# A change to a kernel

A Trainium2 kernel in raw Bass. Each change is traced through the code before it is run; then its result is given, and at the end why.

## The inputs

From the reference program:

~~~python
kernel_name = 'mk_conv_preact_d2_conv_nchw64_2e1203'
~~~

The reference program's inputs, by name, type and shape:

~~~text
x: float32 [8, 64, 256, 256]
L0_conv_weights1: float32 [64, 64, 32, 32]
L0_conv_weights2: float32 [64, 64, 32, 32]
L1_conv_Wq: float32 [64, 64]
L1_conv_bq: float32 [64]
L1_conv_Wk: float32 [64, 64]
L1_conv_bk: float32 [64]
L1_conv_Wv: float32 [64, 64]
L1_conv_bv: float32 [64]
L1_conv_Wo: float32 [8, 64]
L1_conv_bo: float32 [8]
~~~

## The kernel

This version passes the check below. Parts that the changes do not touch are left out, as marked.

~~~python
from contextlib import ExitStack
import concourse.bass as bass
import numpy as np
from concourse import mybir
F32 = mybir.dt.float32
I32 = mybir.dt.int32
U32 = mybir.dt.uint32
ALU = mybir.AluOpType
ACT = mybir.ActivationFunctionType
AX = mybir.AxisListType
P = 128
B, C, H, W = 8, 64, 256, 256
MODES = 32
KH = 2 * MODES
R = 4
GP = 512
J = GP // P
GROUPS = H * W // GP
GROUP_BITS = GROUPS.bit_length() - 1
NG = J * R
SEG = GROUPS // 4
TURN = 8
RX = 8
RR = 4
RP = 4
EPS = 1e-5
CA = C + 1
QO = CA + 2 * R
LAST = TURN - 1
HELPED = NG - 2
EARLY = J - 1
SPREAD = TURN - 1
PIECES = 4
RW = 4
STEPS = 4
VG = 8
C_DR = 0
C_DC = C_DR + 2 * KH
C_DH = C_DC + 2 * MODES
C_DW = C_DH + 2 * P
C_ID = C_DW + W
C_GX = C_ID + P
C_GY = C_GX + NG
C_GM = C_GY + GROUPS + TURN
C_SUM = C_GM + P
C_END = C_SUM + 3 * C - 1
# ... lines 47 to 51 left out
    def weight(k, n):
        return np.where((k == 0) | (k == n - 1), 1.0, 2.0)
    def cosine(a, b, n):
        return np.cos(np.pi * ((a * b) % (2 * (n - 1))) / (n - 1))
# ... lines 56 to 75 left out
def batches(eng, body):
    body(0, 0)
    with eng.Fori(0, (B - 2) // 2) as i:
        body(2 * i + 1, 1)
        body(2 * i + 2, 0)
    body(B - 1, 1)
def slots(eng, body, first=False, last=False, count=SEG):
    turns = count // TURN
    lo, hi = (1 if first else 0), (turns - 1 if last else turns)
    if first:
        for u in range(TURN):
            body(u, u)
    with eng.Fori(lo, hi) as t:
        for u in range(TURN):
            body(TURN * t + u, u)
    if last:
        for u in range(TURN):
            body(TURN * (turns - 1) + u, u)
def uses(s, u, ring):
    return (s - u) // TURN * (TURN // ring) + u // ring + 1
def buffer_of(u):
    return RR if u == LAST else u % RR
def buffer_uses(G, u):
    v = buffer_of(u)
    turns = (G - u) // TURN
    return 2 * turns + u // RR + 1 if v < RR - 1 else turns + 1
def cut(i, piece=0, pieces=1):
    a, b = P * i // SPREAD, P * (i + 1) // SPREAD
    return a + (b - a) * piece // pieces
def units_of(s):
    m, t = divmod(s, SEG // 2)
    first = SEG // 2 * m
    if t < 2:
        return ()
    return (first + 2 * (t - 2), first + 2 * (t - 2) + 1) if t < 4 else (first + t,)
def loads_of(s):
    early = {0: (0, 1), 1: (2, 3), 2: (), 3: (4, 5), 4: (6,), 5: (7,),
             16: (18,), 17: (19,), 18: (), 19: (20, 21), 20: (22,), 21: (23,)}
    return early[s] if s in early else (s + 2,) if s + 2 < SEG else ()
def is_end(s):
    return isinstance(s, int) and s == SEG
def reached(s, lag):
    return not isinstance(s, int) or s >= lag
def value(eng, v):
    return v if isinstance(v, int) else eng.to_reg(v)
def at_least(eng, sem, value):
    if isinstance(value, int) and value <= 0:
        return
    eng.wait_ge(sem, value)
def spectral_conv_and_sampled_attention(nc, x, w1, w2, Wq, bq, Wk, bk, Wv, bv, Wo, bo, consts, out):
    ctx = ExitStack()
    with ctx:
        def sb(name, shape, dt=F32):
            return ctx.enter_context(nc.sbuf_tensor(name, shape, dt))
        def sem(name):
            return ctx.enter_context(nc.semaphore(name))
        def sems(name, n):
            return [sem(f"{name}{i}") for i in range(n)]
        x1 = nc.dram_tensor("x1", (B * GROUPS, C, GP), F32, kind="Internal").ap()
        tab = [nc.dram_tensor(f"x1_rows{i}", (H * W, C), F32, kind="Internal").ap() for i in range(2)]
# ... lines 136 to 151 left out
        wob = sb("wob", [2 * R, C + 1])
        woT = sb("woT", [C + 1, 2 * R])
        waug = sb("waug", [CA, 3 * C + 2 * R])
        norm = sb("norm", [C + 1, C + 1])
        wv = sb("wv", [CA, 2, C])
        qkT = sb("qkT", [C, 2 * CA])
        yT = sb("yT", [CA, GP])
        wqo = sb("wqo", [C + 1, 2, QO])
        xg = sb("xg", [C + 1, RX, GP])
        qs = sb("qs", [P, RR, J * CA])
        idx = sb("idx", [P, RR, NG], U32)
        pos = sb("pos", [P, 2, NG])
        posi = sb("posi", [P, 2, NG], I32)
        posr = sb("posr", [P, 2, NG])
        above = sb("above", [P, 2, NG])
        rows = sb("rows", [P, RR + 1, NG, CA])
        xe = sb("xe", [C + 1, GP])
        pose = sb("pose", [P, 2, 2])
        posei = sb("posei", [P, 2, 2], I32)
# ... lines 171 to 185 left out
        V = xd[0:MODES, :, :, :].rearrange("m a g f -> m (a g f)").rearrange("m (o h k) -> m o h k", o=C, h=2)
# ... lines 187 to 201 left out
        def bank(name):
            return ctx.enter_context(nc.psum_tensor(name, [P, 512], F32))
        ps_qo = [bank("ps_qo0"), bank("ps_qo1")]
        ps_y = bank("ps_y")
        ps_m = bank("ps_m")
        off_early = ps_qo[0][:, J * QO:J * QO + 2 * R]
        idx_early = ps_qo[1][0:2, J * QO:J * QO + P]
        ps_a = bank("ps_a")
        ps_b = [bank(f"ps_b{i}") for i in range(3)]
        PM_SUM, PM_GS, PM_MB, PM_W = 0, 4, 64, 128
        PM_QT = PM_W + 2 * C + 2 * R
        PM_QK = PM_QT + 2 * CA
        q = ps_a[:, 0:J * CA]
        attn = ps_a[:, J * CA:J * CA + NG]
        consts_loaded = sem("consts_loaded")
        weights_loaded = sem("weights_loaded")
        memsets_done = sem("memsets_done")
        w_transposed = sem("w_transposed")
        w_copied = sem("w_copied")
        xg_loaded = sems("xg_loaded", RX)
        qo_ready = sem("qo_ready")
        q_copied = sem("q_copied")
        pos_step = sem("pos_step")
        idx_ready = sem("idx_ready")
        gathered = [sems(f"gathered{u}_", 2) for u in range(RR + 1)]
        xe_loaded = sem("xe_loaded")
        early_step = sem("early_step")
        idxe_ready = sem("idxe_ready")
        idxt_ready = sem("idxt_ready")
        rows_from_sp = sem("rows_from_sp")
        rows_from_act = sem("rows_from_act")
        prod_done = sem("prod_done")
        score_ready = sem("score_ready")
        attn_ready = sem("attn_ready")
        q_staged = sem("q_staged")
        y_turned = sem("y_turned")
        y_kept = sem("y_kept")
        qk_ready = sem("qk_ready")
        qk_done = sem("qk_done")
        pv_done = sem("pv_done")
        y_summed = sem("y_summed")
        y_ready = sem("y_ready")
        out_ready = sem("out_ready")
        out_stored = sems("out_stored", RX)
# ... lines 246 to 277 left out
        STAT_STEPS = 11
        def lead(eng):
            eng.wait_ge(consts_loaded, 16)
        def table_complete(eng, b):
            stored = value(eng, 16 * (SEG // 2) * (b + 1))
            lead(eng)
            for k in range(2):
                eng.wait_ge(rows_stored[k], stored)
        def take_rows(eng, engine, which, landed, G, u, par, piece=0, pieces=1):
            if u == 0:
                return
            if piece == 0:
                ready, used = value(eng, (G - u) // TURN + 1), value(eng, G - u)
                lead(eng)
                eng.wait_ge(idxt_ready, ready)
                at_least(eng, pv_done, used)
            a, b = cut(u - 1, piece, pieces), cut(u - 1, piece + 1, pieces)
            _, picked = nc.values_load_multi_w_load_instructions(
                idxt[which:which + 1, a:b], engines=[engine], min_val=0, max_val=H * W - 1,
                skip_runtime_bounds_check_because="the positions are clamped to the image")
            for k, pixel in enumerate(picked):
                p = a + k
                eng.dma_start(rows[p:p + 1, RR, HELPED + which, 0:C], tab[par][bass.ds(pixel, 1), :]).then_inc(landed, 16)
        def load_weights(eng, n, k, halves):
            m, o = k // (SEG // 2), 4 * (k % (SEG // 2))
            used = value(eng, SEG * n + k - RW + 1)
            lead(eng)
            at_least(eng, mixed, used)
            for half in halves:
                eng.dma_start(wm[C * half:C * (half + 1), k % RW, :, :],
                              w_modes[half][:, o:o + 4, GP * m:GP * (m + 1)]).then_inc(wm_loaded[k % RW], 16)
        block = ctx.enter_context(nc.Block())
        @block.sync
        def _(sp):
# ... lines 312 to 317 left out
            def load_planes(n, s, u, again):
                k = 2 * SEG * n + SEG * again + s
                used, read = value(sp, k - RP + 1), value(sp, SEG * n + (SEG if again else s - RP + 1))
                lead(sp)
                at_least(sp, xa_used, used)
                at_least(sp, rowdct_done, read)
                sp.dma_start(xa[:, u % RP, :, :], x_planes[bass.ds(C * n + 2 * s, 2), :, :].rearrange("i p f -> p i f")
                             ).then_inc(xa_loaded[u % RP], 16)
            def load_mixing(n, s, halves=(0, 1)):
                for k in loads_of(s):
                    load_weights(sp, n, k, halves)
            def load_groups(n, s, u):
                at_least(sp, rows_ready, 2 * (SEG * n + s) - 2)
                sp.dma_start(xd[:, u % 2, 0:2, :],
                             x1[bass.ds(GROUPS * n + 4 * s, 4), :, :].rearrange("(i h) c f -> (h c) i f", h=2)
                             ).then_inc(xd_loaded[u % 2], 16)
            def x1_complete(n):
                for k in range(2):
                    sp.wait_ge(x1_stored[k], 16 * (SEG // 2) * (n + 1))
            def load_x1(G, u):
                at_least(sp, out_stored[u], 16 * (uses(G, u, RX) - 1))
                sp.dma_start(xg[0:C, u, :], x1[bass.ds(G, 1), :, :].rearrange("g c f -> c (g f)")
                             ).then_inc(xg_loaded[u], 16)
            def load_early(G):
                read = value(sp, G - TURN + 1)
                lead(sp)
                at_least(sp, qo_ready, read)
                sp.dma_start(xe[0:C, :], x1[bass.ds(G + LAST, 1), :, :].rearrange("g c f -> c (g f)")
                             ).then_inc(xe_loaded, 16)
            def store_out(G, u):
                ready = value(sp, G + 1)
                lead(sp)
                sp.wait_ge(out_ready, ready)
                b, s = G >> GROUP_BITS, G & (GROUPS - 1)
                if not isinstance(G, int):
                    b = b.with_bounds(max_val=B - 1)
                sp.dma_start(out_v[bass.ds(b, 1), :, bass.ds(s, 1), :].rearrange("b c s f -> c (b s f)"),
                             xg[0:C, u, :]).then_inc(out_stored[u], 16)
            def store_and_load(G, u, load=True):
                if not isinstance(G, int) or G >= 4:
                    store_out(G - 4, (u - 4) % TURN)
                if load:
                    load_x1(G + 2, (u + 2) % TURN)
                    if (u + 2) % TURN == 0:
                        load_early(G + 2)
# ... lines 363 to 370 left out
            slots(sp, lambda s, u: load_groups(0, s, u), first=True)
            def batch(b, par):
                n = b + 1
                G0 = GROUPS * b
                table_complete(sp, b)
                def help_gather(G, u):
                    take_rows(sp, mybir.EngineType.SP, 0, rows_from_sp, G, u, par)
                if isinstance(b, int) and b == B - 1:
                    def slot(s, u):
                        store_and_load(G0 + s, u, load=not (isinstance(s, int) and s >= GROUPS - 2))
                        help_gather(G0 + s, u)
                    slots(sp, slot, last=True, count=GROUPS)
                    return
                def slot_a(s, u):
                    store_and_load(G0 + s, u)
                    load_planes(n, s, u, 0)
                    help_gather(G0 + s, u)
                def slot_b(s, u):
                    store_and_load(G0 + SEG + s, u)
                    load_mixing(n, s)
                    help_gather(G0 + SEG + s, u)
                def slot_c(s, u):
                    store_and_load(G0 + 2 * SEG + s, u)
                    load_planes(n, s, u, 1)
                    help_gather(G0 + 2 * SEG + s, u)
                def slot_d(s, u):
                    store_and_load(G0 + 3 * SEG + s, u)
                    if isinstance(s, int) and s == 0:
                        x1_complete(n)
                    load_groups(n, s, u)
                    help_gather(G0 + 3 * SEG + s, u)
# ... lines 402 to 412 left out
        def _(pool):
            def gather(G, u, par):
                ready, used = value(pool, G + 1), value(pool, G - RR + 1)
                lead(pool)
                pool.wait_ge(idx_ready, ready)
                at_least(pool, pv_done, used)
                v = buffer_of(u)
                for k in range(HELPED if u == LAST else NG):
                    nc.gpsimd.indirect_dma_start(
                        out=rows[:, v, k, 0:C], out_offset=None, in_=tab[par],
                        in_offset=bass.IndirectOffsetOnAxis(ap=idx[:, u % RR, k:k + 1], axis=0),
                    ).then_inc(gathered[v][k * 2 // NG], 16)
            def batch(b, par):
                table_complete(pool, b)
                slots(pool, lambda s, u: gather(GROUPS * b + s, u, par),
                      first=isinstance(b, int) and b == 0, count=GROUPS)
            batches(pool, batch)
        @block.tensor
        def _(pe):
            mm_ = nc.tensor.matmul
            pe.wait_ge(consts_loaded, 16)
            def rowdct(n, s, u):
                k = SEG * n + s
                at_least(pe, t1_written, k - 1)
                at_least(pe, rows_copied, 2 * SEG * n)
                pe.wait_ge(xa_loaded[u % RP], 16 * (2 * SEG // RP * n + uses(s, u, RP)))
                T = ps_b[u % 2][:, 0:4 * KH].rearrange("w (v i k) -> w v i k", v=2, i=2)
                for v in range(2):
                    for i in range(2):
                        for j in range(2):
                            a = j * W + v * P
                            last = mm_(T[:, v, i, :], xa[:, u % RP, i, a:a + P], Dr[:, j, :], start=(j == 0), stop=(j == 1))
                last.then_inc(rowdct_done, 1)
# ... lines 446 to 464 left out
            def mix(n, k):
                scaled = value(pe, SEG * n + k + 1)
                lead(pe)
                pe.wait_ge(wm_scaled, scaled)
                m = k // (SEG // 2)
                for i in range(4):
                    o = 4 * (k % (SEG // 2)) + i
                    last = mm_(ps_b[1 + m][:, :], summing[:, C - 1 - o:3 * C - 1 - o], wm[:, k % RW, i, :],
                               start=(o == 0), stop=(o == C - 1))
                last.then_inc(mixed, 1)
            def modes_to_partitions(n):
# ... lines 476 to 478 left out
                for g in range(VG):
# ... lines 480 to 487 left out
                    last.then_inc(of_transposed, 1)
            def stage_b(n, s):
                if s % (SEG // 2) < 2:
                    coldct(n, 2 * (s // (SEG // 2)) + s % (SEG // 2))
                for k in units_of(s):
                    mix(n, k)
            def columns(n, s, u):
                k = SEG * n + s
                pe.wait_ge(v_staged, k + 1)
                at_least(pe, us_ready, k)
                mm_(ps_b[0][:, 0:W], Vs[:, :, :].rearrange("m i k -> m (i k)"), Dw, start=True, stop=True).then_inc(u_ready, 1)
            def planes(n, s, u):
                k = SEG * n + s
                pe.wait_ge(us_ready, k + 1)
                for i in range(2):
                    at_least(pe, x1_written, 2 * k - 1 + i)
                    h = slice(KH * i, KH * (i + 1))
                    for j in range(2):
                        last = mm_(ps_b[1 + i][:, W * j:W * (j + 1)], Dh[h, j, :], Us[h, u % 2, :], start=True, stop=True)
                    last.then_inc(plane_ready, 1)
            def stage_c(n, s, u):
                if not is_end(s):
                    columns(n, s, u)
                if reached(s, 1):
                    planes(n, s - 1, (u - 1) % TURN)
            def turn_rows(n, s, u):
                loaded = value(pe, 16 * (SEG // 2 * n + uses(s, u, 2)))
                lead(pe)
                pe.wait_ge(xd_loaded[u % 2], loaded)
                for half in range(2):
                    copied = value(pe, 2 * (SEG * n + s) + half - 1)
                    lead(pe)
                    at_least(pe, rows_copied, copied)
                    px = xd[:, u % 2, half, :].rearrange("c (p j) -> c j p", j=J)
                    for j in range(J):
                        last = nc.tensor.transpose(ps_b[half][:, P * j:P * (j + 1)], px[:, j, :], ident)
                    last.then_inc(rows_ready, 1)
            def statistic(f):
                pe.wait_ge(stat_step, STAT_STEPS * f + 5)
                for q in range(2):
                    last = mm_(ps_m[0:C, PM_SUM + q:PM_SUM + q + 1], st[:, C * q:C * (q + 1)], ones[:, 0:1],
                               start=True, stop=True)
                last.then_inc(sums_ready, 1)
                pe.wait_ge(stat_step, STAT_STEPS * f + 6)
                mm_(ps_m[:, PM_GS:PM_GS + 2], gmean, cs[:, :], start=True, stop=True).then_inc(sums_ready, 1)
            def spread_mean(n):
                pe.wait_ge(mean_spread, 2 * n + 1)
                mm_(ps_m[:, PM_MB:PM_MB + C], ones[0:C, :], meanc, start=True, stop=True).then_inc(mean_spread, 1)
            def normalised_weights(n):
                pe.wait_ge(norm_ready, 2 * (n + 1))
                mm_(ps_m[0:CA, PM_W:PM_QT], norm[:, :], waug[:, C:3 * C + 2 * R], start=True, stop=True)
                mm_(ps_m[0:C, PM_QT:PM_QT + CA], waug[:, 2 * C:3 * C], norm[:, :], start=True, stop=True)
                mm_(ps_m[0:C, PM_QT + CA:PM_QK], waug[:, 0:C], norm[:, :], start=True, stop=True).then_inc(wn_ready, 1)
                ready = value(pe, n + 1)
                lead(pe)
                pe.wait_ge(qk_ready, ready)
                mm_(ps_m[0:CA, PM_QK:PM_QK + CA], qkT[:, 0:CA], qkT[:, CA:2 * CA], start=True, stop=True)\
                    .then_inc(qk_done, 1)
            def front(G, u, par):
                at_least(pe, q_copied, G - 1)
                pe.wait_ge(xg_loaded[u], 16 * uses(G, u, RX))
                px = xg[:, u, :].rearrange("c (p j) -> c j p", j=J)
                for j in range(J):
                    last = mm_(ps_qo[u % 2][:, QO * j:QO * (j + 1)], px[:, j, :], wqo[:, par, :], start=True, stop=True)
                if u == 0:
                    loaded = value(pe, 2 * G + 16)
                    lead(pe)
                    pe.wait_ge(xe_loaded, loaded)
                    last = mm_(off_early, xe[:, :].rearrange("c (p j) -> c j p", j=J)[:, EARLY, :], wqo[:, par, CA:QO],
                               start=True, stop=True)
                if u == 1:
                    ready = value(pe, (G - 1) // TURN + 1)
                    lead(pe)
                    pe.wait_ge(idxe_ready, ready)
                    last = nc.tensor.transpose(idx_early, idxe[:, :], ident)
                last.then_inc(qo_ready, 1)
            def turn_sums(G):
                summed, written = value(pe, G + 1), value(pe, G)
                lead(pe)
                pe.wait_ge(y_summed, summed)
                at_least(pe, out_ready, written)
                for j in range(J):
                    last = nc.tensor.transpose(ps_y[0:CA, P * j:P * (j + 1)], ysum[:, j, :], ident)
                last.then_inc(y_turned, 1)
            def project(G, wpar):
                kept = value(pe, G + 1)
                lead(pe)
                pe.wait_ge(y_kept, kept)
                mm_(ps_y[0:C, :], wv[:, wpar, :], yT[:, :], start=True, stop=True).then_inc(y_ready, 1)
            slots(pe, lambda s, u: rowdct(0, s, u), first=True)
            pe.wait_ge(weights_loaded, 16 * 8)
# ... lines 579 to 593 left out
            statistic(1)
            normalised_weights(0)
            pe.wait_ge(wkvqo_ready, 3)
            front(0, 0, 0)
            slots(pe, lambda s, u: turn_rows(0, s, u), first=True)
            def batch(b, par):
                n = b + 1
                G0 = GROUPS * b
                first = isinstance(b, int) and b == 0
                def main(G, u, wpar=par, has_next=True, vpar=par):
                    if has_next:
                        front(G + 1, (u + 1) % TURN, wpar)
                    if not isinstance(G, int) or G >= 3:
                        project(G - 3, vpar)
                    if not isinstance(G, int) or G >= 2:
                        turn_sums(G - 2)
                if isinstance(b, int) and b == B - 1:
                    slots(pe, lambda s, u: main(G0 + s, u, has_next=not (isinstance(s, int) and s == GROUPS - 1),
                                                vpar=1 - par if isinstance(s, int) and s < 3 else par),
                          first=True, last=True, count=GROUPS)
                    return
                def slot_a(s, u):
                    main(G0 + s, u, vpar=1 - par if isinstance(s, int) and s < 3 else par)
                    rowdct(n, s, u)
                def slot_b(s, u):
                    main(G0 + SEG + s, u)
                    stage_b(n, s)
                def slot_c(s, u):
                    main(G0 + 2 * SEG + s, u)
                    stage_c(n, s, u)
                def slot_d(s, u):
                    main(G0 + 3 * SEG + s, u, 1 - par if isinstance(s, int) and s == SEG - 1 else par)
                    turn_rows(n, s, u)
                slots(pe, slot_a, first=True)
                statistic(2 * n)
                spread_mean(n)
                for s in range(SEG):
                    slot_b(s, s % TURN)
                modes_to_partitions(n)
                slots(pe, slot_c, first=True)
                stage_c(n, SEG, 0)
                statistic(2 * n + 1)
                normalised_weights(n)
# ... lines 637 to 647 left out
        def _(dve):
# ... lines 649 to 651 left out
            v_.memset(xe[C:C + 1, :], 1.0).then_inc(memsets_done, 1)
            v_.memset(rows[:, :, :, C:CA], 1.0).then_inc(memsets_done, 1)
            v_.memset(norm[C:C + 1, 0:C], 0.0).then_inc(memsets_done, 1)
            v_.memset(norm[C:C + 1, C:C + 1], 1.0).then_inc(memsets_done, 1)
# ... lines 656 to 661 left out
            def plane_statistics(n, s, phase, planes):
                for i in range(2):
                    last = v_.bn_stats(bn[:, bass.ds(2 * s + i, 1), :].rearrange("p c k -> p (c k)"), planes[:, i, :])
                    last.then_inc(bn_done, 1)
                return last
            def rowdct_statistics(n, s, u):
                dve.wait_ge(xa_loaded[u % RP], 16 * (2 * SEG // RP * n + uses(s, u, RP)))
                plane_statistics(n, s, 0, xa[:, u % RP, :, :])
                dve.wait_ge(bn_done, 4 * SEG * n + 2 * s + 2)
                dve.sem_inc(xa_used, 1)
            def scale_spectrum(n, t):
                dve.wait_ge(coldct_done, STEPS * n + t + 1)
                half = ps_b[0][:, GP // 2 * (t % 2):GP // 2 * (t % 2 + 1)]
                v_.tensor_scalar(half, half, rstd[:, 0:1], None, op0=ALU.mult).then_inc(xds_ready, 1)
            def scale_weights(n, k):
                dve.wait_ge(xds_ready, STEPS * n + 2 * (k // (SEG // 2)) + 2)
                dve.wait_ge(wm_loaded[k % RW], 32 * (SEG // RW * n + k // RW + 1))
                v_.tensor_tensor(wm[:, k % RW, :, :], wm[:, k % RW, :, :], ps_b[0][:, :].unsqueeze(1).broadcast_to([P, 4, GP]),
                                 op=ALU.mult).then_inc(wm_scaled, 1)
            def stage_b(n, s):
                if s % (SEG // 2) < 2:
                    scale_spectrum(n, 2 * (s // (SEG // 2)) + s % (SEG // 2))
                for k in units_of(s):
                    scale_weights(n, k)
            def add_planes(n, s, u):
                k = SEG * n + s
                dve.wait_ge(xa_loaded[u % RP], 16 * (2 * SEG // RP * n + SEG // RP + uses(s, u, RP)))
                at_least(dve, x1_stored[u % 2], 16 * (SEG // 2 * n + uses(s, u, 2) - 1))
                for i in range(2):
                    dve.wait_ge(plane_ready, 2 * k + 1 + i)
                    v_.tensor_tensor(x1o[:, u % 2, i, :], ps_b[1 + i][:, :], xa[:, u % RP, i, :], op=ALU.add)\
                        .then_inc(x1_written, 1)
                dve.wait_ge(x1_written, 2 * k + 2)
                dve.sem_inc(xa_used, 1)
                plane_statistics(n, s, 1, x1o[:, u % 2, :, :])
            def stage_c(n, s, u):
                if reached(s, 1):
                    add_planes(n, s - 1, (u - 1) % TURN)
            def keep_rows(n, s, u):
                at_least(dve, rows_stored[u % 2], 16 * (SEG // 2 * n + uses(s, u, 2) - 1))
                for half in range(2):
                    dve.wait_ge(rows_ready, 2 * (SEG * n + s) + half + 1)
                    v_.tensor_copy(xrows[:, u % 2, 2 * half:2 * half + 2, :].rearrange("p h (j c) -> p h j c", j=J),
                                   ps_b[half][:, :].rearrange("p (j h c) -> p h j c", j=J, h=2))\
                        .then_inc(rows_copied, 1)
            def statistic(n, phase):
                f = STAT_STEPS * (2 * n + phase)
                dve.wait_ge(bn_done, 2 * SEG * (2 * n + phase + 1))
                v_.tensor_tensor(msq[:, :, :], bnv[:, :, :, 1], bnv[:, :, :, 1], op=ALU.mult).then_inc(stat_step, 1)
                v_.tensor_tensor(st[:, 0:C], bnv[:, :, 0, 1], bnv[:, :, 1, 1], op=ALU.add).then_inc(stat_step, 1)
                v_.tensor_tensor(st[:, C:2 * C], bnv[:, :, 0, 2], bnv[:, :, 1, 2], op=ALU.add).then_inc(stat_step, 1)
                dve.wait_ge(stat_step, f + 3)
                v_.tensor_tensor(msqs[:, :], msq[:, :, 0], msq[:, :, 1], op=ALU.add).then_inc(stat_step, 1)
                dve.wait_ge(stat_step, f + 4)
                v_.scalar_tensor_tensor(out=st[:, C:2 * C], in0=msqs[:, :], scalar=float(GP // 2), in1=st[:, C:2 * C],
                                        op0=ALU.mult, op1=ALU.add).then_inc(stat_step, 1)
                dve.wait_ge(sums_ready, 2 * (2 * n + phase) + 1)
                v_.tensor_scalar(cs[:, 0:1], ps_m[0:C, PM_SUM:PM_SUM + 1], float(GP // 2), None, op0=ALU.mult)\
                    .then_inc(mean_raw, 1)
                v_.tensor_copy(cs[:, 1:2], ps_m[0:C, PM_SUM + 1:PM_SUM + 2]).then_inc(mean_raw, 1)
                dve.wait_ge(mean_raw, 2 * (2 * n + phase) + 2)
                dve.sem_inc(stat_step, 1)
                dve.wait_ge(sums_ready, 2 * (2 * n + phase) + 2)
                v_.tensor_copy(gs[:, :], ps_m[:, PM_GS:PM_GS + 2]).then_inc(stat_step, 1)
                dve.wait_ge(stat_step, f + 7)
                v_.tensor_tensor(mm[:, :], gs[:, 0:1], gs[:, 0:1], op=ALU.mult).then_inc(stat_step, 1)
                dve.wait_ge(stat_step, f + 8)
                v_.tensor_tensor(var[:, :], gs[:, 1:2], mm[:, :], op=ALU.subtract).then_inc(stat_step, 1)
                dve.wait_ge(stat_step, f + 9)
                v_.tensor_scalar(vare[:, :], var[:, :], 0.0, EPS, op0=ALU.max, op1=ALU.add).then_inc(stat_step, 1)
                dve.wait_ge(std_ready, 2 * n + phase + 1)
                v_.reciprocal(rstd[:, :], std[:, :]).then_inc(stat_step, 1)
                dve.wait_ge(stat_step, f + 11)
            def subtract_mean(n):
                v_.tensor_scalar(meanc, gmean[:, 0:C], cs[:, 0:1], None, op0=ALU.mult).then_inc(mean_spread, 1)
                dve.wait_ge(mean_spread, 2 * n + 2)
                dve.wait_ge(t1_written, SEG * (n + 1))
                for v in range(2):
                    v_.scalar_tensor_tensor(out=T1[:, v, 0, :], in0=ps_m[:, PM_MB:PM_MB + C], scalar=-2.0 * (H - 1),
                                            in1=T1[:, v, 0, :], op0=ALU.mult, op1=ALU.add).then_inc(t1_adjusted, 1)
            def normalisation(n):
                v_.tensor_scalar(norm[0:C, 0:C], ident[0:C, 0:C], rstd[0:C, 0:1], None, op0=ALU.mult)\
                    .then_inc(norm_ready, 1)
                v_.scalar_tensor_tensor(out=norm[0:C, C:C + 1], in0=gs[0:C, 0:1], scalar=-1.0, in1=rstd[0:C, :],
                                        op0=ALU.mult, op1=ALU.mult).then_inc(norm_ready, 1)
            def front(G, s, u):
                off = ps_qo[u % 2][:, 0:QO * J].rearrange("p (j q) -> p j q", j=J)[:, :, CA:QO]\
                    .rearrange("p j (r a) -> p j r a", a=2)
                px = pos[:, 0, :].rearrange("p (j r) -> p j r", j=J)
                py = pos[:, 1, :].rearrange("p (j r) -> p j r", j=J)
                dve.wait_ge(qo_ready, G + 1)
                v_.tensor_tensor(px, off[:, :, :, 0], gridx.rearrange("p (j r) -> p j r", j=J), op=ALU.add)\
                    .then_inc(pos_step, 1)
                v_.tensor_scalar(py, off[:, :, :, 1], gridy[:, bass.ds(s, 1)], None, op0=ALU.add).then_inc(pos_step, 1)
                dve.wait_ge(pos_step, 7 * G + 2)
                v_.tensor_scalar(pos[:, :, :], pos[:, :, :], 0.0, float(W - 1), op0=ALU.max, op1=ALU.min)\
                    .then_inc(pos_step, 1)
                dve.wait_ge(pos_step, 7 * G + 3)
                v_.tensor_copy(posi[:, :, :], pos[:, :, :]).then_inc(pos_step, 1)
                dve.wait_ge(pos_step, 7 * G + 4)
                v_.tensor_copy(posr[:, :, :], posi[:, :, :]).then_inc(pos_step, 1)
                dve.wait_ge(pos_step, 7 * G + 5)
                v_.tensor_tensor(above[:, :, :], posr[:, :, :], pos[:, :, :], op=ALU.is_gt).then_inc(pos_step, 1)
                dve.wait_ge(pos_step, 7 * G + 6)
                v_.tensor_tensor(posr[:, :, :], posr[:, :, :], above[:, :, :], op=ALU.subtract).then_inc(pos_step, 1)
                dve.wait_ge(pos_step, 7 * G + 7)
                v_.scalar_tensor_tensor(out=idx[:, u % RR, :], in0=posr[:, 1, :], scalar=float(W), in1=posr[:, 0, :],
                                        op0=ALU.mult, op1=ALU.add).then_inc(idx_ready, 1)
                if u == 0:
                    early_front(G, s)
            def early_front(G, s):
                off = off_early.rearrange("p (r a) -> p r a", a=2)[:, R - 2:R, :]
                done = 7 * (G // TURN)
                v_.tensor_tensor(pose[:, 0, :], off[:, :, 0], gridx[:, HELPED:NG], op=ALU.add).then_inc(early_step, 1)
                v_.tensor_scalar(pose[:, 1, :], off[:, :, 1], gridy[:, bass.ds(s + LAST, 1)], None, op0=ALU.add)\
                    .then_inc(early_step, 1)
                dve.wait_ge(early_step, done + 2)
                v_.tensor_scalar(pose[:, :, :], pose[:, :, :], 0.0, float(W - 1), op0=ALU.max, op1=ALU.min)\
                    .then_inc(early_step, 1)
                dve.wait_ge(early_step, done + 3)
                v_.tensor_copy(posei[:, :, :], pose[:, :, :]).then_inc(early_step, 1)
                dve.wait_ge(early_step, done + 4)
                v_.tensor_copy(poser[:, :, :], posei[:, :, :]).then_inc(early_step, 1)
                dve.wait_ge(early_step, done + 5)
                v_.tensor_tensor(abovee[:, :, :], poser[:, :, :], pose[:, :, :], op=ALU.is_gt).then_inc(early_step, 1)
                dve.wait_ge(early_step, done + 6)
                v_.tensor_tensor(poser[:, :, :], poser[:, :, :], abovee[:, :, :], op=ALU.subtract).then_inc(early_step, 1)
                dve.wait_ge(early_step, done + 7)
                v_.scalar_tensor_tensor(out=idxe[:, :], in0=poser[:, 1, :], scalar=float(W), in1=poser[:, 0, :],
                                        op0=ALU.mult, op1=ALU.add).then_inc(idxe_ready, 1)
            def attend(G, u):
                v = buffer_of(u)
                for k in range(2):
                    columns = (HELPED if u == LAST else NG) - NG // 2 if k else NG // 2
                    dve.wait_ge(gathered[v][k], 16 * columns * buffer_uses(G, u))
                if u == LAST:
                    dve.wait_ge(rows_from_sp, 16 * P * ((G - LAST) // TURN + 1))
                    dve.wait_ge(rows_from_act, 16 * P * ((G - LAST) // TURN + 1))
                dve.wait_ge(q_staged, G + 1)
                at_least(dve, y_summed, G)
                q_px = q.rearrange("p (j c) -> p j c", j=J).unsqueeze(2).broadcast_to([P, J, R, CA])
                v_.tensor_tensor(prod[:, :, :].rearrange("p (j r) c -> p j r c", j=J),
                                 rows[:, v, :, :].rearrange("p (j r) c -> p j r c", j=J), q_px, op=ALU.mult)\
                    .then_inc(prod_done, 1)
                dve.wait_ge(prod_done, G + 1)
                v_.tensor_reduce(score[:, :], prod[:, :, :], axis=AX.X, op=ALU.add).then_inc(score_ready, 1)
                dve.wait_ge(attn_ready, G + 1)
                v_.tensor_tensor(pv[:, :, :], rows[:, v, :, :],
                                 attn.unsqueeze(2).broadcast_to([P, NG, CA]), op=ALU.mult).then_inc(pv_done, 1)
                at_least(dve, y_turned, G)
                dve.wait_ge(pv_done, G + 1)
                v_.tensor_reduce(ysum[:, :, :], pv[:, :, :].rearrange("p (j r) c -> p j c r", j=J), axis=AX.X, op=ALU.add)\
                    .then_inc(y_summed, 1)
            def finish(G, u):
                dve.wait_ge(y_ready, G + 1)
                x1_px = xg[0:C, u, :].rearrange("c (p j) -> c j p", j=J)
                v_.tensor_tensor(x1_px, ps_y[0:C, :].rearrange("c (j p) -> c j p", j=J), x1_px, op=ALU.add)\
                    .then_inc(out_ready, 1)
# ... lines 820 to 827 left out
            normalisation(0)
            front(0, 0, 0)
            slots(dve, lambda s, u: keep_rows(0, s, u), first=True)
            def batch(b, par):
                n = b + 1
                G0 = GROUPS * b
                first = isinstance(b, int) and b == 0
                def main(s, u, prepare=None, has_next=True):
                    G = G0 + s
                    if has_next:
                        front(G + 1, s + 1, (u + 1) % TURN)
                    if not isinstance(G, int) or G >= 3:
                        finish(G - 3, (u - 3) % TURN)
                    if prepare:
                        prepare()
                    if not isinstance(G, int) or G >= 1:
                        attend(G - 1, (u - 1) % TURN)
                if isinstance(b, int) and b == B - 1:
                    slots(dve, lambda s, u: main(s, u, None, not (isinstance(s, int) and s == GROUPS - 1)),
                          last=True, count=GROUPS)
                    return
                def slot_a(s, u):
                    main(s, u, lambda: rowdct_statistics(n, s, u))
                def slot_b(s, u):
                    main(SEG + s, u, lambda: stage_b(n, s))
                def slot_c(s, u):
                    main(2 * SEG + s, u, lambda: stage_c(n, s, u))
# ... lines 855 to 870 left out
        def _(act):
            def copy(o, i):
                return nc.scalar.activation(o, i, ACT.Copy)
            def keep_rowdct(n, s, u, rows_piece=None):
                if rows_piece:
                    for i in range(PIECES - 1):
                        rows_piece(i)
                act.wait_ge(rowdct_done, SEG * n + s + 1)
                for i in range(2):
                    last = copy(T1[:, :, :, bass.ds(2 * s + i, 1)].rearrange("w v k c -> w v (k c)"),
                                ps_b[u % 2][:, 0:4 * KH].rearrange("w (v i k) -> w v i k", v=2, i=2)[:, :, i, :])
                last.then_inc(t1_written, 1)
            def modes_to_partitions(n):
                act.wait_ge(mixed, SEG * (n + 1))
                at_least(act, of_transposed, VG * n)
                for m in range(2):
                    copy(ofs[:, GP * m:GP * (m + 1)], ps_b[1 + m][:, :]).then_inc(ofs_ready, 1)
                for g in range(VG):
                    act.wait_ge(of_transposed, VG * n + g + 1)
                    a, b = MODES // VG * g, MODES // VG * (g + 1)
                    copy(V[:, :, :, a:b].rearrange("m o h k -> m k h o"),
                         ps_b[g % 3][0:MODES, :].rearrange("m (k h o) -> m k h o", k=MODES // VG, h=2)).then_inc(v_written, 1)
            def stage_channels(n, s, u):
                k = SEG * n + s
                act.wait_ge(memsets_done, 10)
                at_least(act, u_ready, k)
                for i in range(2):
                    last = copy(Vs[MODES * i:MODES * (i + 1), i, :],
                                V[:, bass.ds(2 * s + i, 1), :, :].rearrange("m o h k -> m (o h k)"))
                last.then_inc(v_staged, 1)
            def keep_columns(n, s, u):
                k = SEG * n + s
                act.wait_ge(u_ready, k + 1)
                at_least(act, plane_ready, 2 * (k - 1))
                copy(Us[:, u % 2, :], ps_b[0][:, 0:W]).then_inc(us_ready, 1)
            def store_x1(n, s, u):
                k = SEG * n + s
                act.wait_ge(x1_written, 2 * k + 2)
                act.dma_start(x1[bass.ds(GROUPS * n, GROUPS), bass.ds(2 * s, 2), :], x1o[:, u % 2, :, :])\
                    .then_inc(x1_stored[u % 2], 16)
            def stage_c(n, s, u, rows_piece=None):
                if not is_end(s):
                    stage_channels(n, s, u)
                if rows_piece:
                    rows_piece(0)
                if reached(s, 2):
                    store_x1(n, s - 2, (u - 2) % TURN)
                if rows_piece:
                    rows_piece(1)
                    rows_piece(2)
                if not is_end(s):
                    keep_columns(n, s, u)
                else:
                    store_x1(n, SEG - 1, TURN - 1)
            def before_c(n):
                act.wait_ge(v_written, VG * (n + 1))
                for k in range(2):
                    at_least(act, rows_stored[k], 16 * (SEG // 2) * n)
            def keep_rows(n, s, u, par, rows_piece=None):
                if rows_piece:
                    for i in range(PIECES - 1):
                        rows_piece(i)
                act.wait_ge(rows_copied, 2 * (SEG * n + s) + 2)
                act.dma_start(tab_v[par][bass.ds(4 * s, 4), :, :].rearrange("g p f -> p g f"), xrows[:, u % 2, :, :])\
                    .then_inc(rows_stored[u % 2], 16)
            def deviation(n, phase):
                act.wait_ge(stat_step, STAT_STEPS * (2 * n + phase) + 10)
                nc.scalar.activation(std[:, :], vare[:, :], ACT.Sqrt).then_inc(std_ready, 1)
            def keep_weights(n, par):
                act.wait_ge(wn_ready, n + 1)
                copy(wv[:, par, :], ps_m[0:CA, PM_W:PM_W + C]).then_inc(wkvqo_ready, 1)
                copy(wqo[:, par, CA:QO], ps_m[0:CA, PM_W + 2 * C:PM_QT]).then_inc(wkvqo_ready, 1)
                copy(qkT[:, :], ps_m[0:C, PM_QT:PM_QK]).then_inc(qk_ready, 1)
                act.wait_ge(qk_done, n + 1)
                copy(wqo[:, par, 0:CA], ps_m[0:CA, PM_QK:PM_QK + CA]).then_inc(wkvqo_ready, 1)
            def front(G, u):
                act.wait_ge(qo_ready, G + 1)
                act.wait_ge(pos_step, 7 * G + 2)
                if u == 0:
                    act.wait_ge(early_step, 7 * (G // TURN) + 2)
                if u == 1:
                    at_least(act, rows_from_sp, 16 * P * ((G - 1) // TURN))
                    at_least(act, rows_from_act, 16 * P * ((G - 1) // TURN))
                    copy(idxt[:, :], idx_early).then_inc(idxt_ready, 1)
                at_least(act, q_staged, G - RR + 1)
                copy(qs[:, u % RR, :].rearrange("p (j c) -> p j c", j=J),
                     ps_qo[u % 2][:, 0:QO * J].rearrange("p (j q) -> p j q", j=J)[:, :, 0:CA]).then_inc(q_copied, 1)
            def keep_sums(G):
                act.wait_ge(y_turned, G + 1)
                at_least(act, y_ready, G)
                copy(yT[:, :], ps_y[0:CA, :]).then_inc(y_kept, 1)
            def attend(G, u, rows_piece=None):
                act.wait_ge(q_copied, G + 1)
                at_least(act, pv_done, G)
                copy(q, qs[:, u % RR, :]).then_inc(q_staged, 1)
                if rows_piece:
                    rows_piece(PIECES - 1)
                act.wait_ge(score_ready, G + 1)
                nc.scalar.activation(attn, score[:, :], ACT.Sigmoid, scale=float(C) ** -0.5)\
                    .then_inc(attn_ready, 1)
            for k in range(RW):
                load_weights(act, 0, k, (1,))
            slots(act, lambda s, u: keep_rowdct(0, s, u), first=True)
            act.wait_ge(w_transposed, 1)
            copy(waug[:, 0:3 * C], ps_m[0:C + 1, 0:3 * C]).then_inc(w_copied, 1)
            copy(woT[:, :], ps_m[0:C + 1, 3 * C:3 * C + 2 * R]).then_inc(w_copied, 1)
            act.wait_ge(w_transposed, 2)
            copy(waug[:, 3 * C:3 * C + 2 * R], ps_m[0:C + 1, 256:256 + 2 * R]).then_inc(w_copied, 1)
            deviation(0, 0)
            for k in range(RW, SEG):
# ... lines 981 to 987 left out
            front(0, 0)
            slots(act, lambda s, u: keep_rows(0, s, u, 0), first=True)
            def batch(b, par):
                n = b + 1
                G0 = GROUPS * b
                first = isinstance(b, int) and b == 0
                def main(G, u, prepare=None, has_next=True):
                    def rows_piece(i):
                        take_rows(act, mybir.EngineType.Activation, 1, rows_from_act, G, u, par, i, PIECES)
                    if has_next:
                        front(G + 1, (u + 1) % TURN)
                    if prepare:
                        prepare(rows_piece)
                    else:
                        for i in range(PIECES - 1):
                            rows_piece(i)
                    if not isinstance(G, int) or G >= 2:
                        keep_sums(G - 2)
                    if not isinstance(G, int) or G >= 1:
                        attend(G - 1, (u - 1) % TURN, rows_piece)
                table_complete(act, b)
                if isinstance(b, int) and b == B - 1:
                    slots(act, lambda s, u: main(G0 + s, u, None, not (isinstance(s, int) and s == GROUPS - 1)),
                          last=True, count=GROUPS)
                    return
                def slot_a(s, u):
                    main(G0 + s, u, lambda rows_piece: keep_rowdct(n, s, u, rows_piece))
                def slot_b(s, u):
                    main(G0 + SEG + s, u)
                def slot_c(s, u):
                    main(G0 + 2 * SEG + s, u, lambda rows_piece: stage_c(n, s, u, rows_piece))
                def slot_d(s, u):
                    main(G0 + 3 * SEG + s, u, lambda rows_piece: keep_rows(n, s, u, 1 - par, rows_piece))
# ... lines 1021 to 1034 left out
_INS = ["x", "L0_conv_weights1", "L0_conv_weights2", "L1_conv_Wq", "L1_conv_bq", "L1_conv_Wk", "L1_conv_bk",
        "L1_conv_Wv", "L1_conv_bv", "L1_conv_Wo", "L1_conv_bo"]
def kernel(**inputs):
# ... lines 1038 to 1044 left out
    for name, a in named:
        arrays[f"in_{name}"] = a
        args.append(nc.dram_tensor(f"in_{name}", a.shape, _mybir.dt.from_np(a.dtype), kind="ExternalInput").ap())
    args.append(nc.dram_tensor("out_x", (B, C, H, W), _mybir.dt.float32, kind="ExternalOutput").ap())
# ... lines 1049 to 1052 left out
~~~

## The check

Each version is built for the chip and then run in the instruction-level simulator with its race detector on. The run must end, and the outputs must be finite and agree with the reference within bounds. A version can fail by a data race, a semaphore race, a deadlock, NaN or inf, wrong values, a read of memory that it has not written, or a refusal by the build. The simulator fills memory that was never written with NaN and refuses most reads of bytes that still belong to an earlier tile. The race detector takes semaphore waits and drains, with what follows from them, as order. Queue order serves between TensorE's matmuls and transposes, except in the row-tile case below; on another engine it does not order a compute instruction's write after an earlier compute instruction's read, whatever the distance. It also counts as data races, when nothing orders them, two engines on one PSUM bank and 32-partition quadrant, reads included; two matmuls from different row tiles of one tiling mode into one bank and quadrant; and two Pool instructions in which different Q7 cores both read or both write the same 16 partitions, the cores being counted from each operand's start partition. A wait on an engine's compute instruction covers its earlier compute instructions. Most reads of SBUF or PSUM bytes last written under another tensor's name are refused, padding included.

## Change 1, to the kernel above

~~~diff
--- before.py
+++ after.py
@@ -158,7 +158,6 @@
         yT = sb("yT", [CA, GP])
         wqo = sb("wqo", [C + 1, 2, QO])
         xg = sb("xg", [C + 1, RX, GP])
-        qs = sb("qs", [P, RR, J * CA])
         idx = sb("idx", [P, RR, NG], U32)
         pos = sb("pos", [P, 2, NG])
         posi = sb("posi", [P, 2, NG], I32)
@@ -211,8 +210,7 @@
         PM_SUM, PM_GS, PM_MB, PM_W = 0, 4, 64, 128
         PM_QT = PM_W + 2 * C + 2 * R
         PM_QK = PM_QT + 2 * CA
-        q = ps_a[:, 0:J * CA]
-        attn = ps_a[:, J * CA:J * CA + NG]
+        attn = ps_a[:, 0:NG]
         consts_loaded = sem("consts_loaded")
         weights_loaded = sem("weights_loaded")
         memsets_done = sem("memsets_done")
@@ -220,7 +218,6 @@
         w_copied = sem("w_copied")
         xg_loaded = sems("xg_loaded", RX)
         qo_ready = sem("qo_ready")
-        q_copied = sem("q_copied")
         pos_step = sem("pos_step")
         idx_ready = sem("idx_ready")
         gathered = [sems(f"gathered{u}_", 2) for u in range(RR + 1)]
@@ -233,7 +230,6 @@
         prod_done = sem("prod_done")
         score_ready = sem("score_ready")
         attn_ready = sem("attn_ready")
-        q_staged = sem("q_staged")
         y_turned = sem("y_turned")
         y_kept = sem("y_kept")
         qk_ready = sem("qk_ready")
@@ -544,7 +540,13 @@
                 mm_(ps_m[0:CA, PM_QK:PM_QK + CA], qkT[:, 0:CA], qkT[:, CA:2 * CA], start=True, stop=True)\
                     .then_inc(qk_done, 1)
             def front(G, u, par):
-                at_least(pe, q_copied, G - 1)
+                multiplied = value(pe, G - 1)
+                lead(pe)
+                at_least(pe, prod_done, multiplied)
+                if u == 3:
+                    taken = value(pe, (G - 3) // TURN + 1)
+                    lead(pe)
+                    pe.wait_ge(idxt_ready, taken)
                 pe.wait_ge(xg_loaded[u], 16 * uses(G, u, RX))
                 px = xg[:, u, :].rearrange("c (p j) -> c j p", j=J)
                 for j in range(J):
@@ -600,30 +602,29 @@
                 n = b + 1
                 G0 = GROUPS * b
                 first = isinstance(b, int) and b == 0
-                def main(G, u, wpar=par, has_next=True, vpar=par):
-                    if has_next:
-                        front(G + 1, (u + 1) % TURN, wpar)
+                def main(G, u, prepare=None, wpar=par, has_next=True, vpar=par):
                     if not isinstance(G, int) or G >= 3:
                         project(G - 3, vpar)
                     if not isinstance(G, int) or G >= 2:
                         turn_sums(G - 2)
+                    if prepare:
+                        prepare()
+                    if has_next:
+                        front(G + 1, (u + 1) % TURN, wpar)
                 if isinstance(b, int) and b == B - 1:
                     slots(pe, lambda s, u: main(G0 + s, u, has_next=not (isinstance(s, int) and s == GROUPS - 1),
                                                 vpar=1 - par if isinstance(s, int) and s < 3 else par),
                           first=True, last=True, count=GROUPS)
                     return
                 def slot_a(s, u):
-                    main(G0 + s, u, vpar=1 - par if isinstance(s, int) and s < 3 else par)
-                    rowdct(n, s, u)
+                    main(G0 + s, u, lambda: rowdct(n, s, u), vpar=1 - par if isinstance(s, int) and s < 3 else par)
                 def slot_b(s, u):
-                    main(G0 + SEG + s, u)
-                    stage_b(n, s)
+                    main(G0 + SEG + s, u, lambda: stage_b(n, s))
                 def slot_c(s, u):
-                    main(G0 + 2 * SEG + s, u)
-                    stage_c(n, s, u)
+                    main(G0 + 2 * SEG + s, u, lambda: stage_c(n, s, u))
                 def slot_d(s, u):
-                    main(G0 + 3 * SEG + s, u, 1 - par if isinstance(s, int) and s == SEG - 1 else par)
-                    turn_rows(n, s, u)
+                    main(G0 + 3 * SEG + s, u, lambda: turn_rows(n, s, u),
+                         1 - par if isinstance(s, int) and s == SEG - 1 else par)
                 slots(pe, slot_a, first=True)
                 statistic(2 * n)
                 spread_mean(n)
@@ -797,9 +798,8 @@
                 if u == LAST:
                     dve.wait_ge(rows_from_sp, 16 * P * ((G - LAST) // TURN + 1))
                     dve.wait_ge(rows_from_act, 16 * P * ((G - LAST) // TURN + 1))
-                dve.wait_ge(q_staged, G + 1)
                 at_least(dve, y_summed, G)
-                q_px = q.rearrange("p (j c) -> p j c", j=J).unsqueeze(2).broadcast_to([P, J, R, CA])
+                q_px = ps_qo[u % 2][:, 0:QO * J].rearrange("p (j q) -> p j q", j=J)[:, :, 0:CA].unsqueeze(2).broadcast_to([P, J, R, CA])
                 v_.tensor_tensor(prod[:, :, :].rearrange("p (j r) c -> p j r c", j=J),
                                  rows[:, v, :, :].rearrange("p (j r) c -> p j r c", j=J), q_px, op=ALU.mult)\
                     .then_inc(prod_done, 1)
@@ -834,14 +834,14 @@
                 first = isinstance(b, int) and b == 0
                 def main(s, u, prepare=None, has_next=True):
                     G = G0 + s
-                    if has_next:
-                        front(G + 1, s + 1, (u + 1) % TURN)
                     if not isinstance(G, int) or G >= 3:
                         finish(G - 3, (u - 3) % TURN)
                     if prepare:
                         prepare()
                     if not isinstance(G, int) or G >= 1:
                         attend(G - 1, (u - 1) % TURN)
+                    if has_next:
+                        front(G + 1, s + 1, (u + 1) % TURN)
                 if isinstance(b, int) and b == B - 1:
                     slots(dve, lambda s, u: main(s, u, None, not (isinstance(s, int) and s == GROUPS - 1)),
                           last=True, count=GROUPS)
@@ -944,25 +944,17 @@
                 act.wait_ge(qk_done, n + 1)
                 copy(wqo[:, par, 0:CA], ps_m[0:CA, PM_QK:PM_QK + CA]).then_inc(wkvqo_ready, 1)
             def front(G, u):
-                act.wait_ge(qo_ready, G + 1)
-                act.wait_ge(pos_step, 7 * G + 2)
-                if u == 0:
-                    act.wait_ge(early_step, 7 * (G // TURN) + 2)
                 if u == 1:
+                    act.wait_ge(qo_ready, G + 1)
+                    act.wait_ge(pos_step, 7 * G + 2)
                     at_least(act, rows_from_sp, 16 * P * ((G - 1) // TURN))
                     at_least(act, rows_from_act, 16 * P * ((G - 1) // TURN))
                     copy(idxt[:, :], idx_early).then_inc(idxt_ready, 1)
-                at_least(act, q_staged, G - RR + 1)
-                copy(qs[:, u % RR, :].rearrange("p (j c) -> p j c", j=J),
-                     ps_qo[u % 2][:, 0:QO * J].rearrange("p (j q) -> p j q", j=J)[:, :, 0:CA]).then_inc(q_copied, 1)
             def keep_sums(G):
                 act.wait_ge(y_turned, G + 1)
                 at_least(act, y_ready, G)
                 copy(yT[:, :], ps_y[0:CA, :]).then_inc(y_kept, 1)
             def attend(G, u, rows_piece=None):
-                act.wait_ge(q_copied, G + 1)
-                at_least(act, pv_done, G)
-                copy(q, qs[:, u % RR, :]).then_inc(q_staged, 1)
                 if rows_piece:
                     rows_piece(PIECES - 1)
                 act.wait_ge(score_ready, G + 1)
@@ -994,8 +986,6 @@
                 def main(G, u, prepare=None, has_next=True):
                     def rows_piece(i):
                         take_rows(act, mybir.EngineType.Activation, 1, rows_from_act, G, u, par, i, PIECES)
-                    if has_next:
-                        front(G + 1, (u + 1) % TURN)
                     if prepare:
                         prepare(rows_piece)
                     else:
@@ -1005,6 +995,8 @@
                         keep_sums(G - 2)
                     if not isinstance(G, int) or G >= 1:
                         attend(G - 1, (u - 1) % TURN, rows_piece)
+                    if has_next:
+                        front(G + 1, (u + 1) % TURN)
                 table_complete(act, b)
                 if isinstance(b, int) and b == B - 1:
                     slots(act, lambda s, u: main(G0 + s, u, None, not (isinstance(s, int) and s == GROUPS - 1)),
~~~

### Trace

1. Hunks in order.
 - `qs` (SBUF) is dropped. `q` in `ps_a` is dropped and `attn` moves to `ps_a[:, 0:NG]`.
 - Semaphores `q_copied` and `q_staged` are dropped.
 - PE `front` waits on `prod_done >= G-1`, and at `u == 3` on `idxt_ready`.
 - PE `main` becomes project, turn_sums, prepare, front, with new positional `prepare`; the slot callers are rewritten.
 - DVE `attend` reads q from `ps_qo[u % 2]` with row step QO and no longer waits on `q_staged`.
 - DVE `main` becomes finish, prepare, attend, front.
 - ACT `front` keeps only the `u == 1` copy of `idx_early`. ACT `attend` loses the q copy. ACT `main` puts front last.

2. Operand legality of the new `q_px`. QO = 65 + 8 = 73 and J*QO = 292, so columns 0:65 of each 73 are selected, giving [P, 4, 4, 65] with steps 73, 0, 1. That is three free dims, as with the old q. The other input, `rows`, is SBUF, so there is one PSUM input, which the Trainium skill's PSUM page permits. `off_early` ends at column 300 and `idx_early` at 420, inside 512. The bytes come from the front matmul `ps_qo[u % 2][:, QO * j:QO * (j + 1)]` under the same name. Legal.

3. Is q complete when `attend(G)` reads it? DVE `front(G)` ran `dve.wait_ge(qo_ready, G + 1)` at the end of DVE main(G-1), and `attend(G)` runs in main(G+1). For G=0 the pre-batch `front(0, 0, 0)` waits for 1. The increment sits on the last PE instruction of that front, the u=0 or u=1 extra included. Closed.

4. Can PE overwrite q too soon? `front(G)` reuses the bank of G-2 and waits for `prod_done >= G-1`. Increment G-1 belongs to `attend(G-2)`.
 - G=0 and 1: no wait, and the banks are fresh.
 - G=2: 1, from attend(0).
 - G=9: 8, from attend(7), which reads `ps_qo[1]`.
 - The last, G=1023: 1022, from attend(1021).
 The offset reads of DVE `front(G-2)` and `early_front` come earlier on DVE than that multiply, so the same wait covers them. Closed by `at_least(pe, prod_done, multiplied)`.

5. The remaining reader is ACT's copy of `idx_early` from `ps_qo[1]`, at G=8t+1. The next PE write to that bank is G=8t+3, where `taken = (G-3)//TURN+1 = t+1`, the count that this copy produces. At G=3 it waits for 1, at G=11 for 2. A matmul write therefore follows the copy.

6. Does ACT's copy collide with DVE on `ps_qo[1]`, quadrant 0? The skill's PSUM page counts two reads by different engines on one bank and quadrant as a collision.
 - Against DVE `front(8t+1)`: ACT waits for `pos_step >= 7G+2`, which covers both PSUM-reading instructions. The later ones are SBUF only.
 - Against DVE `attend(8t+1)`, the new read: no `idxt_ready` wait stands there. Take G=1. ACT front(1) is at the end of ACT main(0), and ACT attend(0) in main(1) follows it and increments `attn_ready` to 1. DVE attend(0) has `dve.wait_ge(attn_ready, 1)` before its pv, and attend(1) comes later on DVE. That wait covers ACT's earlier copy. For G=9, attend(8) waits for 9, incremented in ACT main(9), after the copy at the end of main(8).
 The move of front before the following attend leaves this chain whole. Ordered.

7. `attn` at the start of `ps_a`. ACT attend(G) writes after `score_ready >= G+1`; that reduction follows pv(G-1), the last DVE reader, on DVE. The removed `pv_done` wait is thus replaced by this one. DVE reads after `attn_ready`. No other engine uses `ps_a` in the printed lines. `score` is rewritten only after DVE has waited for the activation reading it. Closed.

8. Do the moved calls form a cycle? Take a general G.
 - PE main(G): `project(G-3)` needs y_kept G-2, from ACT main(G-1). `turn_sums(G-2)` needs y_summed G-1, from DVE main(G-1), and out_ready G-2, from `finish(G-3)` at the head of DVE main(G), which needs only that project.
 - PE prepare precedes front. DVE prepare and ACT prepare in main(G) need PE's prepare, already ahead of PE's new wait.
 - PE front(G+1) needs prod_done G from DVE attend(G-1) in main(G), which needs gathers of G-1, indexed at the end of DVE main(G-2), and attn_ready G-1 in the attend before it.
 - DVE front(G+1) then needs qo_ready G+2. PE gives it after that product.
 Had PE's front stayed ahead of prepare, it would have blocked DVE's prepare; the order avoids this.

9. Prepare bodies by hand. In slot_a, `rowdct` needs t1_written from ACT two slots back. In slot_b, `mix` needs wm_scaled from DVE prepare of the same slot, preceded only by finish. In slot_c, `columns` needs v_staged from ACT's prepare in main(G), before which ACT's front(G) at u=1 needs only PE front(G) and DVE front(G), ends of main(G-1). In slot_d, `turn_rows` needs copies 2k-1 and 2k, of the previous slot or the first half. None needs this slot's attend. The body of `coldct` is left out; its place in `stage_b`, ahead of `mix`, is unchanged.

10. Helper rows. `take_rows` at u=1 in main(8t+1) needs idxt_ready t+1, given at the end of ACT main(8t). That copy needs the earlier turn's rows: 16*128*t from SP and ACT, all issued by u=7. At t=0 the wait is skipped. ACT's last piece runs in attend before the score wait; SP's pv_done >= 8t comes from DVE main(8t). No cycle.

11. Did removed waits order anything else? PE's old link to ACT survives through prod_done and DVE's earlier attn_ready waits. The first front with `1 - par` is 31 slots after `keep_weights`. ACT's T1, Vs, yT and Us writes have own waits (`rowdct_done`, `u_ready`, `y_ready`, `plane_ready`). On DVE, pos, posr and idx writes follow self-waits on `pos_step`, and idx[G+1] follows the gather wait of attend(G-3). `idxe` rewriting follows a qo_ready wait after the transpose.

12. Signature: `slot_d` passes prepare then wpar; the last batch and slot_a use keywords. The new symbolic `value(pe, ...)` calls have the form already used in project. The left-out batch tails are unseen; the functions they could call keep their arguments.

13. The riskiest new access is DVE's multiply on `ps_qo[1]` beside ACT's copy of `idx_early`; it is closed by `dve.wait_ge(attn_ready, G + 1)` of the preceding attend, with `idxt_ready` at u=3 closing PE's side. No race, cycle or changed value was found. The forecast is a pass, with residual doubt over unseen tails and register use.

Verdict before the run: it passes the check (chance of passing: 87 in 100).

### Result

The version passed the check.

## Why change 1 passed

A near version deadlocked:

~~~text
DeadlockException: Deadlock detected!
simulate(): machine quiescent with 10 timeline(s) still parked — deadlock:
  Core 0: ACT waits for DVE, DVE waits for ACT.
  The program has branches, so an instruction said to be still to come may never run.
  Core 0: ACT is stuck at I-92083 (FusedRegOps, just before kernel.py:873): pos_step (Sem114) is 63 and must be >= 65. DVE I-47062 (TensorTensor, kernel.py:754) would add 1, but comes 4 instructions after I-47055, where DVE is stuck; 1448 more instructions would add to it.
[cut]
~~~

From that version to this one:

~~~diff
--- before.py
+++ after.py
@@ -987,6 +987,4 @@
                     def rows_piece(i):
                         take_rows(act, mybir.EngineType.Activation, 1, rows_from_act, G, u, par, i, PIECES)
-                    if has_next:
-                        front(G + 1, (u + 1) % TURN)
                     if prepare:
                         prepare(rows_piece)
@@ -998,4 +996,6 @@
                     if not isinstance(G, int) or G >= 1:
                         attend(G - 1, (u - 1) % TURN, rows_piece)
+                    if has_next:
+                        front(G + 1, (u + 1) % TURN)
                 table_complete(act, b)
                 if isinstance(b, int) and b == B - 1:
~~~

The place most easily broken is ACT's one remaining wait on DVE's `front`: at `u == 1`, `act.wait_ge(pos_step, 7 * G + 2)`. DVE's `main` now runs `attend(G - 1, ...)` before `front(G + 1, ...)`, and that attend waits for `attn_ready`, which ACT's own `attend` increments. ACT must therefore issue `attend(G - 1)` before it waits in `front(G + 1)`. Its moved `if has_next: front(...)`, now after `attend`, does this.

The near version kept ACT's front first. Its message fits G = 9: 7*9 + 2 = 65 is needed, and 63 = 7*9 says that DVE finished fronts 0 to 8. ACT main(8) stood in `front(9)` with `attend(7)` still ahead. DVE main(8) had `front(9)` behind `attend(7)`, where it likely waited for `attn_ready` >= 8; the cut message names ACT and DVE but not that wait. Trip G = 1 escapes because main(0) has no attend.

The rule comes from the code: each engine takes its waits in program order. The passing run shows that this order ends. The same order keeps ACT's read of `idx_early` ahead of DVE's multiply on `ps_qo[1]`, through the previous attend's `attn_ready`.

On a chip. No chip run of this version is shown, and a pass in the simulator leaves that open.

The trace in hindsight. Steps 6, 8 and 9 carried the forecast: step 9 put "PE front(G) and DVE front(G), ends of main(G-1)" ahead of ACT's front(G), which holds only with the new order. No step tested ACT's front ahead of its attend, the near version's cycle; step 8 weighed only PE's front.

Step 9 is false in "of the previous slot or the first half": `2 * (SEG * n + s) + half - 1` gives 2k-1 and 2k, and both counts are reached by the previous slots' copies. Its conclusion stands. Step 9's "needs only" for ACT's front(G) at u=1 also leaves out that front's waits on `rows_from_sp` and `rows_from_act`, which step 10 takes up.

Step 11's "31 slots after `keep_weights`" and step 12's "keep their arguments" rested on left-out lines. The pass settles the doubts over unseen tails and register use, in the simulator only.

To carry over. When a change moves one engine's step behind a wait on a second engine, check that the second engine issues what that wait needs before it waits for the moved step. Try the first trip on which both branches run, here G = 9 rather than G = 1.
